# A change to a kernel

A Trainium2 kernel in raw Bass. Each change is traced through the code before it is run; then its result is given, and at the end why.

## The inputs

The reference program's inputs, by name, type and shape:

~~~text
x: float32 [32, 128, 128]
cond_256: float32 [32, 32]
L0_cond_Wq: float32 [128, 128]
L0_cond_Wk: float32 [128, 128]
L0_cond_Wv: float32 [128, 128]
L0_cond_Wo: float32 [128, 128]
L0_cond_g1w: float32 [128, 32]
L0_cond_g1b: float32 [128]
L0_cond_b1w: float32 [128, 32]
L0_cond_b1b: float32 [128]
L0_cond_g2w: float32 [128, 32]
L0_cond_g2b: float32 [128]
L0_cond_b2w: float32 [128, 32]
L0_cond_b2b: float32 [128]
L0_cond_gate_w: float32 [512, 128]
L0_cond_hid_w: float32 [512, 128]
L0_cond_out_w: float32 [128, 512]
~~~

## The kernel

This version passes the check below. Parts that the changes do not touch are left out, as marked.

~~~python
from contextlib import ExitStack
import concourse.bass as bass
from concourse import mybir
ALU = mybir.AluOpType
ACT = mybir.ActivationFunctionType
AX = mybir.AxisListType
F32 = mybir.dt.float32
F32R = mybir.dt.float32r
BF16 = mybir.dt.bfloat16
EPS = 1e-6
def bass_cond_transformer_block(
    nc: bass.Bass,
    x: bass.AP,
    cond: bass.AP,
    mod_w: bass.AP,
    mod_b: bass.AP,
    attn_w: bass.AP,
    ffn_in_w: bass.AP,
    ffn_out_w: bass.AP,
    out: bass.AP,
):
    L, B, D = x.shape
    DT = cond.shape[0]
    H = 16
    DH = D // H
    HC = ffn_out_w.shape[1]
    NB = 4
    G = B // NB
    W = NB * L
    HQ = 4
    CH = H // HQ
    NK = NB * CH
    NP = 4
    VW = 32
    PARTS = 3
    Q_PART = [0, 0, 0, 1, 1, 2]
    K_PART = [0, 1, 2, 0, 1, 0]
    ROWS = DH * len(Q_PART)
    RAW_ROWS = 96
    SHIFT = RAW_ROWS
    STK = 16 * 2 * len(Q_PART)
    SCALE = float(DH) ** -0.5
    assert D == 128 and L == 128 and W == 512 and B % (2 * NB) == 0 and H * DH == D and HC == 4
    PV_LAG = 2
    RAW_LAG = 4
    OT, TR4, NORM, TRO, OTC, WO = 5, 7, 8, 9, 10, 10
    X1, XT2, XN2, HI2 = 11, 16, 16, 17
    MS_SLOT, XT_SLOT, XN_SLOT, HI_SLOT = 2, 9, 10, 12
    V_SLOT, VC_SLOT, Q_SLOT, K_SLOT = 17, 18, 18, 19
    CT_SLOT, SHIFT_SLOT = 20, 21
    FFN_SLOT = 22
    LAST_SLOT = 30
    HALF = NB // 2
    ctx = ExitStack()
    with ctx:
        def sb(name, shape, dt=F32):
            return ctx.enter_context(nc.sbuf_tensor(name, shape, dt))
        def bank(name):
            return ctx.enter_context(nc.psum_tensor(name, [128, 512], F32))
        def sem(name):
            return ctx.enter_context(nc.semaphore(name))
# ... lines 62 to 75 left out
        x_s = sb("x_s", [L, B * D])
# ... lines 77 to 121 left out
        s_out = sem("s_out")
# ... lines 123 to 131 left out
        s_q, s_qhi, s_qrest, s_qmid, s_qlo = sem("s_q"), sem("s_qhi"), sem("s_qrest"), sem("s_qmid"), sem("s_qlo")
        s_k, s_khi, s_krest, s_kmid, s_klo = sem("s_k"), sem("s_khi"), sem("s_krest"), sem("s_kmid"), sem("s_klo")
        s_raw, s_max, s_maxT, s_shi, s_slo = sem("s_raw"), sem("s_max"), sem("s_maxT"), sem("s_shi"), sem("s_slo")
        s_score, s_exp, s_pv, s_ot, s_tr4, s_rden = (sem("s_score"), sem("s_exp"), sem("s_pv"), sem("s_ot"),
                                                     sem("s_tr4"), sem("s_rden"))
        s_o, s_oTp, s_oT, s_wo, s_x1 = sem("s_o"), sem("s_oTp"), sem("s_oT"), sem("s_wo"), sem("s_x1")
        s_ms2, s_inv2, s_xs2, s_xt2, s_xn2, s_hi2, s_lo2 = (sem("s_ms2"), sem("s_inv2"), sem("s_xs2"), sem("s_xt2"),
                                                            sem("s_xn2"), sem("s_hi2"), sem("s_lo2"))
        s_gate, s_up, s_tanh, s_gated, s_h, s_y, s_resid, s_fin = (
            sem("s_gate"), sem("s_up"), sem("s_tanh"), sem("s_gated"), sem("s_h"), sem("s_y"), sem("s_resid"),
            sem("s_fin"))
        def num(g):
            return g[0] * 2 + g[1]
        def plus(g, n):
            return (g[0] + (g[1] + n) // 2, (g[1] + n) % 2)
        def cols(g):
            return bass.ds(num(g) * W, W)
        def places(w):
            if isinstance(w[0], int):
                return {0: (HALF, NB), G: (0, HALF)}.get(num(w), (0, NB))
            return 0, NB
        def window_cols(w):
            p0, p1 = places(w)
            return bass.ds(num(w) * W + (p0 - HALF) * D, (p1 - p0) * D)
        def in_window(g, b):
            return (g[1] + (b >= HALF)) % 2, (b + HALF) % NB
        def run_steps(eng, step):
            step(None, None, (0, 0), None)
            step(None, (0, 0), (0, 1), None)
            step((0, 0), (0, 1), (1, 0), (0, 0))
            step((0, 1), (1, 0), (1, 1), (0, 1))
            with eng.Fori(1, G // 2 - 1) as i:
                for u in range(2):
                    step((i, u), plus((i, u), 1), plus((i, u), 2), (i, u))
            step((G // 2 - 1, 0), (G // 2 - 1, 1), None, (G // 2 - 1, 0))
            step((G // 2 - 1, 1), None, None, (G // 2 - 1, 1))
            step(None, None, None, (G // 2, 0))
        block = ctx.enter_context(nc.Block())
        @block.sync
        def _(sp):
            def ahead(value):
                return value if isinstance(value, int) else sp.compute_val(value)
            def stack_rows(g, n, dst, parts, part_of, part, ready):
                sp.wait_ge(ready, n)
                for r in range(len(part_of)):
                    if part_of[r] == part:
                        sp.dma_start(dst[g[1]][DH * r:DH * r + DH, :, :].rearrange("d h w -> d (h w)"),
                                     parts[:, part, :]).then_inc(s_stack[g[1]], 16)
            def step(c, b, a, w):
                if w is not None:
                    places_w = places(w)
                    width = (places_w[1] - places_w[0]) * D
                    w_at = ahead(num(w) * W + (places_w[0] - HALF) * D)
                    w_done = ahead(num(w) + 1)
                if c is not None:
                    scores_before, scores_done = ahead(NK * num(c)), ahead(NK * (num(c) + 1))
                if b is not None:
                    b_done = ahead(num(b) + 1)
                if a is not None:
                    a_done = ahead(num(a) + 1)
                if b is not None:
                    if c is not None:
                        sp.wait_ge(s_score, scores_before)
                    sp.wait_ge(s_shi, b_done)
                    sp.dma_start(qs[b[1]][SHIFT:SHIFT + 1, :, :].rearrange("d h w -> d (h w)"),
                                 shift[:, 0, :]).then_inc(s_shiftrow[b[1]], 16)
                    sp.wait_ge(s_slo, b_done)
                    sp.dma_start(qs[b[1]][SHIFT + 1:SHIFT + 2, :, :].rearrange("d h w -> d (h w)"),
                                 shift[:, 1, :]).then_inc(s_shiftrow[b[1]], 16)
                if a is not None:
                    if c is not None:
                        sp.wait_ge(s_score, scores_done)
                    else:
                        sp.wait_ge(s_zeroq[a[1]], 1)
                        sp.wait_ge(s_zerok[a[1]], 1)
                    stack_rows(a, a_done, qs, qp, Q_PART, 0, s_qhi)
                    stack_rows(a, a_done, qs, qp, Q_PART, 1, s_qmid)
                    stack_rows(a, a_done, ks, kp, K_PART, 0, s_khi)
                    stack_rows(a, a_done, ks, kp, K_PART, 1, s_kmid)
                    stack_rows(a, a_done, qs, qp, Q_PART, 2, s_qlo)
                    stack_rows(a, a_done, ks, kp, K_PART, 2, s_klo)
                if w is not None:
                    sp.wait_ge(s_fin, w_done)
                    sp.dma_start(out.rearrange("l b d -> l (b d)")[:, bass.ds(w_at, width)],
                                 x_s[:, bass.ds(w_at, width)]).then_inc(s_out, 16)
            x_cols = x.rearrange("l b d -> l (b d)")
            sp.dma_start(x_s[:, 0:W], x_cols[:, 0:W]).then_inc(s_x[0], 16)
            sp.dma_start(attn_w_s[:], attn_w).then_inc(s_attnw, 16)
            sp.dma_start(x_s[:, W:2 * W], x_cols[:, W:2 * W]).then_inc(s_x[1], 16)
            sp.dma_start(ffn_in_s[:], ffn_in_w).then_inc(s_ffnin, 16)
            sp.dma_start(ffn_out_s[:], ffn_out_w).then_inc(s_ffnout, 16)
            sp.dma_start(x_s[:, 2 * W:], x_cols[:, 2 * W:]).then_inc(s_xrest, 16)
            run_steps(sp, step)
            sp.wait_ge(s_out, 16 * (G + 1))
        @block.tensor
        def _(pe):
            def split_product(dst, w_hi, w_lo, v_hi, v_lo):
                pe.matmul(dst, w_hi, v_hi, start=True, stop=False)
                pe.matmul(dst, w_hi, v_lo, start=False, stop=False)
                return pe.matmul(dst, w_lo, v_hi, start=False, stop=True)
            def a_transpose(g, c):
                pe.wait_ge(s_xs1, num(g) + 1)
                if c is not None:
                    pe.wait_ge(s_o, NB * num(c) + 1)
                else:
                    pe.wait_ge(s_va, num(g))
                for b in range(NB):
                    mm = pe.transpose(tok[:, b * L:(b + 1) * L], xs1[:, b, :], ident[:])
                mm.then_inc(s_xt1, 1)
            def a_values(g, c):
                pe.wait_ge(s_xn1, NB * (num(g) + 1))
                if c is not None:
                    pe.wait_ge(s_o, NB * num(c) + 3)
                for b in range(NB):
                    mm = pe.matmul(tok[:, b * L:(b + 1) * L], xn1[:, b, :], attn_w_s[:, 2, :], start=True, stop=True)
                mm.then_inc(s_v, 1)
            def a_query(g, c):
                if c is not None:
                    pe.wait_ge(s_exp, NK * (num(c) + 1) - 1)
                else:
                    pe.wait_ge(s_qrest, num(g))
                pe.wait_ge(s_lo1, num(g) + 1)
                split_product(score[0][:], qk_hi[:, 0, :], qk_lo[:, 0, :], xn1_hi[:], xn1_lo[:]).then_inc(s_q, 1)
            def a_key(g, c):
                if c is not None:
                    pe.wait_ge(s_exp, NK * (num(c) + 1))
                else:
                    pe.wait_ge(s_krest, num(g))
                split_product(score[1][:], qk_hi[:, 1, :], qk_lo[:, 1, :], xn1_hi[:], xn1_lo[:]).then_inc(s_k, 1)
            def b_raw(g, c, k):
                b, ch = k // CH, k % CH
                if k == 0:
                    pe.wait_ge(s_stack[g[1]], STK * (g[0] + 1))
                    if c is not None:
                        pe.wait_ge(s_h, HC * num(c))
                if k >= 2:
                    pe.wait_ge(s_max, NK * num(g) + k - 1)
                for j in range(HQ):
                    h = ch * HQ + j
                    mm = pe.matmul(gate_up[k % 2][:, j * L:(j + 1) * L], qs[g[1]][0:RAW_ROWS, h, b * L:(b + 1) * L],
                                   ks[g[1]][0:RAW_ROWS, h, b * L:(b + 1) * L], start=True, stop=True)
                mm.then_inc(s_raw, 1)
            def b_maxT(g):
                pe.wait_ge(s_max, NK * (num(g) + 1))
                pe.transpose(gate_up[0][:, 0:L], nmax[:], ident[:]).then_inc(s_maxT, 1)
            def c_scores(g, k, first_a):
                b, ch = k // CH, k % CH
                if k == 0:
                    pe.wait_ge(s_shiftrow[g[1]], 32 * (g[0] + 1))
                    pe.wait_ge(s_exp, NK * num(g))
                    if first_a is not None:
                        pe.wait_ge(s_qrest, num(first_a))
                        pe.wait_ge(s_krest, num(first_a))
                if k >= 2:
                    pe.wait_ge(s_exp, NK * num(g) + k - 1)
                for j in range(HQ):
                    h = ch * HQ + j
                    mm = pe.matmul(score[k % 2][:, j * L:(j + 1) * L], ks[g[1]][:, h, b * L:(b + 1) * L],
                                   qs[g[1]][:, h, b * L:(b + 1) * L], start=True, stop=True)
                mm.then_inc(s_score, 1)
            def c_pv(g, k):
                b, ch = k // CH, k % CH
                if k == 0:
                    pe.wait_ge(s_va, num(g) + 1)
                    pe.wait_ge(s_ot, NB * num(g))
                    pe.wait_ge(s_fin, num(g))
                if ch == 0 and b >= 2:
                    pe.wait_ge(s_ot, NB * num(g) + b - 1)
                pe.wait_ge(s_exp, NK * num(g) + k + 1)
                for j in range(HQ):
                    h = ch * HQ + j
                    mm = pe.matmul(pv[b % 2][VW * j:VW * j + VW, ch * L:(ch + 1) * L], va[g[1]][:, b, h, :],
                                   p_s[:, k % NP, j * L:(j + 1) * L], start=True, stop=True)
                mm.then_inc(s_pv, 1)
            def c_tr4(g, b, a):
                pe.wait_ge(s_ot, NB * num(g) + b + 1)
                pe.wait_ge(s_o, NB * num(g) + b)
                if b == 0 and a is not None:
                    pe.wait_ge(s_va, num(a))
                if b == 1 and a is not None:
                    pe.wait_ge(s_xn1, NB * (num(a) + 1))
                if b == 3 and a is not None:
                    pe.wait_ge(s_va, num(a) + 1)
                for ch in range(CH):
                    mm = pe.transpose(tok[:, ch * 128:(ch + 1) * 128], ot_s[:, b % 2, ch * L:(ch + 1) * L], ident[:])
                mm.then_inc(s_tr4, 1)
            def c_tro(g, b):
                pe.wait_ge(s_o, NB * num(g) + b + 1)
                if b >= 2:
                    pe.wait_ge(s_xn2, NB * num(g) + b - 1)
                else:
                    pe.wait_ge(s_xn2, NB * num(g))
                pe.wait_ge(s_x1, NB * num(g) + b)
                pe.transpose(small[:, 0:L], o_s[:], ident[:]).then_inc(s_oTp, 1)
            def c_wo(g, b):
                pe.wait_ge(s_oT, NB * num(g) + b + 1)
                pe.matmul(small[:, L:2 * L], oT_s[:], attn_w_s[:, 3, :], start=True, stop=True).then_inc(s_wo, 1)
            def d_xt2(g, b):
                pe.wait_ge(s_xs2, NB * num(g) + b + 1)
                pe.wait_ge(s_x1, NB * num(g) + min(b + 2, NB))
                pe.transpose(small[:, 2 * L:3 * L], xs2[:, b, :], ident[:]).then_inc(s_xt2, 1)
            def d_gate_up(w, ch, b):
                if ch == 0:
                    if not (isinstance(w[0], int) and num(w) == G):
                        pe.wait_ge(s_lo2, NB * num(w) + HALF)
                    else:
                        pe.wait_ge(s_lo2, NB * G)
                    if b is not None:
                        pe.wait_ge(s_slo, num(b) + 1)
                        pe.wait_ge(s_max, NK * (num(b) + 1))
                    else:
                        pe.wait_ge(s_h, HC * num(w))
                else:
                    pe.wait_ge(s_gated, HC * num(w) + ch)
                p0, p1 = places(w)
                cs, ns = slice(ch * 128, ch * 128 + 128), slice(p0 * L, p1 * L)
                hi, lo = (x[:, w[1], p0:p1, :].rearrange("d b l -> d (b l)") for x in (xn2_hi, xn2_lo))
                split_product(gate_up[0][:, ns], ffn_hi[:, 0, cs], ffn_lo[:, 0, cs], hi, lo).then_inc(s_gate, 1)
                if ch > 0:
                    pe.wait_ge(s_h, HC * num(w) + ch)
                split_product(gate_up[1][:, ns], ffn_hi[:, 1, cs], ffn_lo[:, 1, cs], hi, lo).then_inc(s_up, 1)
            def d_out(w, ch, c):
                if ch == 0:
                    if c is not None:
                        pe.wait_ge(s_ot, NB * (num(c) + 1))
                    else:
                        pe.wait_ge(s_fin, num(w))
                pe.wait_ge(s_h, HC * num(w) + ch + 1)
                p0, p1 = places(w)
                for p in range(p0, p1):
                    mm = pe.matmul(ffn_y[:, p * D:(p + 1) * D], hT[:, ch % 2, p * L:(p + 1) * L], ffn_out_s[:, ch, :],
                                   start=(ch == 0 and p == p0), stop=(ch == HC - 1), skip_group_check=True)
                mm.then_inc(s_y, 1)
            def step(c, b, a, w):
                first_a = plus(c, 2) if c is not None and a is not None else ((G // 2, 0) if c is not None else None)
                for s in range(LAST_SLOT + 1):
                    if c is not None:
                        if s < NK:
                            c_scores(c, s, first_a)
                        if 0 <= s - PV_LAG < NK:
                            c_pv(c, s - PV_LAG)
                    if b is not None and 0 <= s - RAW_LAG < NK:
                        b_raw(b, c, s - RAW_LAG)
                    if a is not None and s == XT_SLOT:
                        a_transpose(a, c)
                    if a is not None and s == V_SLOT:
                        a_values(a, c)
                    for n in range(NB if c is not None else 0):
                        if s == 4 * n + TR4:
                            c_tr4(c, n, a)
                        if s == 4 * n + TRO:
                            c_tro(c, n)
                        if s == 4 * n + WO:
                            c_wo(c, n)
                        if s == 4 * n + XT2:
                            d_xt2(c, n)
                    if b is not None and s == CT_SLOT:
                        b_maxT(b)
                    if a is not None and s == Q_SLOT:
                        a_query(a, c)
                    if a is not None and s == K_SLOT:
                        a_key(a, c)
                    if w is not None and 0 <= s - FFN_SLOT < HC:
                        d_gate_up(w, s - FFN_SLOT, b)
                    if w is not None and 0 <= s - FFN_SLOT - 1 < HC:
                        d_out(w, s - FFN_SLOT - 1, c)
            pe.wait_ge(s_modw, 48)
            for i in range(4):
                mm = pe.matmul(small[:, i * B:(i + 1) * B], mod_w_s[:, i, :], cond_s[:], start=True, stop=True)
# ... lines 401 to 408 left out
        def _(act):
            def a_norm(g, c):
                act.wait_ge(s_xt1, num(g) + 1)
                act.wait_ge(s_v, num(g))
                act.wait_ge(s_lo1, num(g))
                for b in range(NB):
                    act.activation(xn1[:, b, :], tok[:, b * L:(b + 1) * L], ACT.Identity,
                                   scale=mod[:, 0, bass.ds(num(g) * NB + b, 1)],
                                   bias=mod[:, 1, bass.ds(num(g) * NB + b, 1)]).then_inc(s_xn1, 1)
            def a_values(g, c):
                act.wait_ge(s_v, num(g) + 1)
                if c is not None:
                    act.wait_ge(s_pv, NK * (num(c) + 1))
                act.activation(va[g[1]][:, :, :, 0:DH].rearrange("l b h d -> l (b h) d"),
                               tok[:].rearrange("l (n d) -> l n d", d=DH), ACT.Copy).then_inc(s_va, 1)
            def a_high(g, ready, src, dst, done):
                act.wait_ge(ready, num(g) + 1)
                before = plus(g, -1)
                if not (isinstance(g[0], int) and num(g) == 0):
                    act.wait_ge(s_stack[before[1]], STK * (before[0] + 1))
                act.activation(dst[:, 0, :], src[:], ACT.Copy).then_inc(done, 1)
            def a_middle(g, ready, rest, dst, done):
                act.wait_ge(ready, num(g) + 1)
                act.activation(dst[:, 1, :], rest[:], ACT.Copy).then_inc(done, 1)
            def c_exp(g, k):
                act.wait_ge(s_score, NK * num(g) + k + 1)
                if k == 0:
                    act.wait_ge(s_pv, NK * num(g))
                if k >= NP:
                    act.wait_ge(s_pv, NK * num(g) + k - NP + 1)
                act.activation(p_s[:, k % NP, :], score[k % 2][:], ACT.Exp, scale=SCALE).then_inc(s_exp, 1)
            def c_ot(g, b):
                act.wait_ge(s_pv, NK * num(g) + CH * (b + 1))
                if b >= 2:
                    act.wait_ge(s_tr4, NB * num(g) + b - 1)
                else:
                    act.wait_ge(s_tr4, NB * num(g))
                act.activation(ot_s[:, b % 2, :], pv[b % 2][:], ACT.Copy).then_inc(s_ot, 1)
            def c_oT(g, b):
                act.wait_ge(s_oTp, NB * num(g) + b + 1)
                act.wait_ge(s_wo, NB * num(g) + b)
                act.activation(oT_s[:], small[:, 0:L], ACT.Copy).then_inc(s_oT, 1)
            def d_norm(g, b):
                act.wait_ge(s_xt2, NB * num(g) + b + 1)
                act.wait_ge(s_lo2, NB * num(g))
                act.activation(xn2[:, b, :], small[:, 2 * L:3 * L], ACT.Identity,
                               scale=mod[:, 2, bass.ds(num(g) * NB + b, 1)],
                               bias=mod[:, 3, bass.ds(num(g) * NB + b, 1)]).then_inc(s_xn2, 1)
            def d_tanh(w, ch):
                act.wait_ge(s_gate, HC * num(w) + ch + 1)
                if ch < 2:
                    act.wait_ge(s_gated, HC * num(w))
                else:
                    act.wait_ge(s_gated, HC * num(w) + ch - 1)
                ns = slice(places(w)[0] * L, places(w)[1] * L)
                act.activation(th[:, ch % 2, ns], gate_up[0][:, ns], ACT.Tanh, scale=0.5).then_inc(s_tanh, 1)
            def step(c, b, a, w):
                for s in range(LAST_SLOT + 1):
                    for n in range(NB if c is not None else 0):
                        if s == 4 * n + OTC:
                            c_oT(c, n)
                    if c is not None and s < NK:
                        c_exp(c, s)
                    for n in range(NB if c is not None else 0):
                        if s == 4 * n + OT:
                            c_ot(c, n)
                        if s == 4 * n + XN2:
                            d_norm(c, n)
                    if a is not None and s == XN_SLOT:
                        a_norm(a, c)
                    if a is not None and s == VC_SLOT:
                        a_values(a, c)
                    if a is not None and s == Q_SLOT:
                        a_high(a, s_q, score[0], qp, s_qhi)
                    if a is not None and s == Q_SLOT + 1:
                        a_middle(a, s_qrest, q_rest, qp, s_qmid)
                    if a is not None and s == K_SLOT:
                        a_high(a, s_k, score[1], kp, s_khi)
                    if a is not None and s == K_SLOT + 1:
                        a_middle(a, s_krest, k_rest, kp, s_kmid)
                    if w is not None and 0 <= s - FFN_SLOT < HC:
                        d_tanh(w, s - FFN_SLOT)
            act.dma_start(mod_w_s[:], mod_w).then_inc(s_modw, 16)
            act.dma_start(cond_s[:], cond).then_inc(s_modw, 16)
            act.dma_start(mod_b_s[:], mod_b).then_inc(s_modw, 16)
# ... lines 494 to 502 left out
        def _(dve):
            def a_mean(g, c):
                if c is None:
                    dve.wait_ge(s_x[g[1]], 16)
                else:
                    dve.wait_ge(s_xrest, 16)
                dve.wait_ge(s_ms1, num(g))
                for b in range(NB):
                    xb = x_s[:, bass.ds(num(g) * W + b * D, D)]
                    dve.scalar_tensor_tensor(out=sqx[:, b, :], in0=xb, scalar=1.0 / D, in1=xb, op0=ALU.mult, op1=ALU.mult,
                                             accum_out=sq1[:, b:b + 1]).then_inc(s_sq1, 1)
                dve.wait_ge(s_sq1, NB * (num(g) + 1))
                dve.tensor_scalar(ms1[:], sq1[:], EPS, None, ALU.add).then_inc(s_ms1, 1)
            def a_hi(g):
                dve.wait_ge(s_xn1, NB * (num(g) + 1))
                dve.wait_ge(s_k, num(g))
                dve.wait_ge(s_lo1, num(g))
                dve.tensor_copy(xn1_hi[:], xn1[:].rearrange("d b l -> d (b l)")).then_inc(s_hi1, 1)
            def a_rest(g, src, parts, rest, high, lowest, done):
                dve.wait_ge(high, num(g) + 1)
                dve.wait_ge(lowest, num(g))
                dve.tensor_tensor(rest[:], src[:], parts[:, 0, :], ALU.subtract).then_inc(done, 1)
            def b_max(g, k):
                b, ch = k // CH, k % CH
                dve.wait_ge(s_raw, NK * num(g) + k + 1)
                if k == 0:
                    dve.wait_ge(s_maxT, num(g))
                heads = nmax[:, ch * HQ * NB:(ch + 1) * HQ * NB].rearrange("l (j b) -> l j b", b=NB)
                dve.tensor_reduce(heads[:, :, b], gate_up[k % 2][:].rearrange("l (j m) -> l j m", j=HQ),
                                  AX.X, ALU.max, negate=True).then_inc(s_max, 1)
            def b_shift(g):
                dve.wait_ge(s_maxT, num(g) + 1)
                before = plus(g, -1)
                if not (isinstance(g[0], int) and num(g) == 0):
                    dve.wait_ge(s_shiftrow[before[1]], 32 * (before[0] + 1))
                dve.tensor_copy(shift[:, 0, :], gate_up[0][0:H * NB, 0:L]).then_inc(s_shi, 1)
                dve.wait_ge(s_shi, num(g) + 1)
                dve.tensor_tensor(shift[:, 1, :], gate_up[0][0:H * NB, 0:L], shift[:, 0, :],
                                  ALU.subtract).then_inc(s_slo, 1)
            def c_norm(g, b):
                dve.wait_ge(s_tr4, NB * num(g) + b + 1)
                heads = tok[:].rearrange("l (h v) -> l h v", v=VW)
                dve.reciprocal(rden[:], heads[:, :, DH]).then_inc(s_rden, 1)
                dve.wait_ge(s_rden, NB * num(g) + b + 1)
                dve.wait_ge(s_oTp, NB * num(g) + b)
                dve.tensor_tensor(o_s[:].rearrange("l (h d) -> l h d", h=H), heads[:, :, 0:DH],
                                  rden[:].unsqueeze(2).to_broadcast([L, H, DH]), ALU.mult).then_inc(s_o, 1)
            def c_x1(g, b):
                dve.wait_ge(s_wo, NB * num(g) + b + 1)
                if b == 0:
                    dve.wait_ge(s_resid, 2 * num(g))
                dve.tensor_tensor(x1[:, b, :], small[:, L:2 * L], x_s[:, bass.ds(num(g) * W + b * D, D)],
                                  ALU.add).then_inc(s_x1, 1)
                dve.wait_ge(s_x1, NB * num(g) + b + 1)
                dve.wait_ge(s_ms2, NB * num(g))
                dve.tensor_tensor_reduce(sqx1[:, b, :], x1[:, b, :], x1[:, b, :], 1.0 / D, EPS, ALU.mult, ALU.add,
                                         ms2[:, b:b + 1]).then_inc(s_ms2, 1)
            def d_hi(g, b):
                dve.wait_ge(s_xn2, NB * num(g) + b + 1)
                if b == HALF:
                    dve.wait_ge(s_up, HC * num(g))
                    dve.wait_ge(s_lo2, NB * num(g) + HALF)
                u, p = in_window(g, b)
                dve.tensor_copy(xn2_hi[:, u, p, :], xn2[:, b, :]).then_inc(s_hi2, 1)
            def d_hidden(w, ch):
                ns = slice(places(w)[0] * L, places(w)[1] * L)
                dve.wait_ge(s_tanh, HC * num(w) + ch + 1)
                dve.wait_ge(s_h, HC * num(w) + ch)
                dve.scalar_tensor_tensor(out=gated[:, ns], in0=th[:, ch % 2, ns], scalar=1.0, in1=gate_up[0][:, ns],
                                         op0=ALU.add, op1=ALU.mult).then_inc(s_gated, 1)
                dve.wait_ge(s_up, HC * num(w) + ch + 1)
                dve.wait_ge(s_gated, HC * num(w) + ch + 1)
                if ch < 2:
                    dve.wait_ge(s_y, HC * num(w))
                else:
                    dve.wait_ge(s_y, HC * num(w) + ch - 1)
                dve.scalar_tensor_tensor(out=hT[:, ch % 2, ns], in0=gated[:, ns], scalar=0.5, in1=gate_up[1][:, ns],
                                         op0=ALU.mult, op1=ALU.mult).then_inc(s_h, 1)
            def d_final(w):
                p0, p1 = places(w)
                dve.wait_ge(s_y, HC * (num(w) + 1))
                if isinstance(w[0], int) and num(w) == G:
                    dve.wait_ge(s_resid, 2 * G)
                else:
                    dve.wait_ge(s_resid, 2 * num(w) + 1)
                dve.tensor_tensor(x_s[:, window_cols(w)], ffn_y[:, p0 * D:p1 * D],
                                  resid[:, w[1], p0:p1, :].rearrange("l b d -> l (b d)"), ALU.add).then_inc(s_fin, 1)
            def step(c, b, a, w):
                for s in range(LAST_SLOT + 1):
                    for n in range(NB if c is not None else 0):
                        if s == 4 * n + NORM:
                            c_norm(c, n)
                        if s == 4 * n + X1:
                            c_x1(c, n)
                        if s == 4 * n + HI2:
                            d_hi(c, n)
                    if b is not None and 0 <= s - RAW_LAG < NK:
                        b_max(b, s - RAW_LAG)
                    if a is not None and s == MS_SLOT:
                        a_mean(a, c)
                    if a is not None and s == HI_SLOT:
                        a_hi(a)
                    if b is not None and s == SHIFT_SLOT:
                        b_shift(b)
                    if a is not None and s == Q_SLOT:
                        a_rest(a, score[0], qp, q_rest, s_qhi, s_qlo, s_qrest)
                    if a is not None and s == K_SLOT:
                        a_rest(a, score[1], kp, k_rest, s_khi, s_klo, s_krest)
                    if w is not None and 0 <= s - FFN_SLOT < HC:
                        d_hidden(w, s - FFN_SLOT)
                    if w is not None and s == FFN_SLOT + HC + 1:
                        d_final(w)
            dve.memset(qs[0][:].bitcast(F32), 0.0).then_inc(s_zeroq[0], 1)
            dve.memset(ones[:], 1.0).then_inc(s_ones, 1)
            dve.wait_ge(s_modp, 1)
# ... lines 618 to 628 left out
        def _(pool):
            def a_inv(g):
                pool.wait_ge(s_ms1, num(g) + 1)
                pool.wait_ge(s_xs1, num(g))
                pool.tensor_tensor(inv1[:], ms1[:], mhalf[:], ALU.pow).then_inc(s_inv1, 1)
            def a_scale(g):
                pool.wait_ge(s_inv1, num(g) + 1)
                pool.wait_ge(s_xt1, num(g))
                pool.tensor_tensor(xs1[:], x_s[:, cols(g)].rearrange("l (b d) -> l b d", b=NB),
                                   inv1[:].unsqueeze(2).to_broadcast([L, NB, D]), ALU.mult).then_inc(s_xs1, 1)
            def a_lo(g):
                pool.wait_ge(s_hi1, num(g) + 1)
                pool.wait_ge(s_k, num(g))
                pool.tensor_tensor(xn1_lo[:], xn1[:].rearrange("d b l -> d (b l)"), xn1_hi[:].bitcast(F32),
                                   ALU.subtract).then_inc(s_lo1, 1)
            def a_lowest(g, rest, parts, mid, done):
                pool.wait_ge(mid, num(g) + 1)
                before = plus(g, -1)
                if not (isinstance(g[0], int) and num(g) == 0):
                    pool.wait_ge(s_stack[before[1]], STK * (before[0] + 1))
                pool.tensor_tensor(parts[:, 2, :], rest[:], parts[:, 1, :], ALU.subtract).then_inc(done, 1)
            def d_inv(g, b):
                pool.wait_ge(s_ms2, NB * num(g) + b + 1)
                pool.wait_ge(s_xs2, NB * num(g))
                pool.tensor_tensor(inv2[:, b:b + 1], ms2[:, b:b + 1], mhalf[:, 0:1], ALU.pow).then_inc(s_inv2, 1)
            def d_scale(g, b):
                pool.wait_ge(s_inv2, NB * num(g) + b + 1)
                pool.wait_ge(s_xt2, NB * num(g))
                pool.tensor_tensor(xs2[:, b, :], x1[:, b, :], inv2[:, b:b + 1].to_broadcast([L, D]),
                                   ALU.mult).then_inc(s_xs2, 1)
            def d_lo(g, b):
                pool.wait_ge(s_hi2, NB * num(g) + b + 1)
                if b == HALF:
                    pool.wait_ge(s_up, HC * num(g))
                u, p = in_window(g, b)
                pool.tensor_tensor(xn2_lo[:, u, p, :], xn2[:, b, :], xn2_hi[:, u, p, :].bitcast(F32),
                                   ALU.subtract).then_inc(s_lo2, 1)
            def d_resid(g, b):
                pool.wait_ge(s_x1, NB * num(g) + b + HALF)
                if b == HALF:
                    pool.wait_ge(s_fin, num(g))
                u, p = in_window(g, b)
                pool.tensor_tensor(resid[:, u, p:p + HALF, :], x1[:, b:b + HALF, :],
                                   x_s[:, bass.ds(num(g) * W + b * D, HALF * D)].rearrange("l (b d) -> l b d", b=HALF),
                                   ALU.add).then_inc(s_resid, 1)
            def step(c, b, a, w):
                for s in range(LAST_SLOT + 1):
                    for n in range(NB if c is not None else 0):
                        if s == 4 * n + X1:
                            d_inv(c, n)
                            d_scale(c, n)
                        if s == 4 * n + HI2:
                            d_lo(c, n)
                        if s == 4 * n + X1 + 2 and n % HALF == HALF - 1:
                            d_resid(c, n + 1 - HALF)
                    if a is not None and s == MS_SLOT:
                        a_inv(a)
                        a_scale(a)
                    if a is not None and s == HI_SLOT:
                        a_lo(a)
                    if a is not None and s == Q_SLOT:
                        a_lowest(a, q_rest, qp, s_qmid, s_qlo)
                    if a is not None and s == K_SLOT:
                        a_lowest(a, k_rest, kp, s_kmid, s_klo)
# ... lines 693 to 711 left out
def kernel(x, cond_256, L0_cond_Wq, L0_cond_Wk, L0_cond_Wv, L0_cond_Wo, L0_cond_g1w, L0_cond_g1b, L0_cond_b1w,
# ... lines 713 to 720 left out
    def dim_head(w):
        return w.reshape(heads, dim // heads, dim).transpose(1, 0, 2).reshape(dim, dim)
# ... lines 723 to 734 left out
    aps = [nc.dram_tensor(n, a.shape, mybir.dt.from_np(a.dtype), kind="ExternalInput").ap() for n, a in arrays.items()]
    batch, length, _ = x.shape
    out = nc.dram_tensor("out_y", (length, batch, dim), F32, kind="ExternalOutput").ap()
# ... lines 738 to 741 left out
~~~

## The check

Each version is built for the chip and then run in the instruction-level simulator with its race detector on. The run must end, and the outputs must be finite and agree with the reference within bounds. A version can fail by a data race, a semaphore race, a deadlock, NaN or inf, wrong values, a read of memory that it has not written, or a refusal by the build. The simulator fills memory that was never written with NaN and refuses most reads of bytes that still belong to an earlier tile.

## Change 1, to the kernel above

~~~diff
--- before.py
+++ after.py
@@ -48,8 +48,10 @@
     MS_SLOT, XT_SLOT, XN_SLOT, HI_SLOT = 2, 9, 10, 12
     V_SLOT, VC_SLOT, Q_SLOT, K_SLOT = 17, 18, 18, 19
     CT_SLOT, SHIFT_SLOT = 20, 21
-    FFN_SLOT = 22
-    LAST_SLOT = 30
+    FFN_SLOT = -2
+    FFN_LATE = 5
+    FIRST_SLOT, LAST_SLOT = -2, 22
+    SLOTS = LAST_SLOT - FIRST_SLOT + 1
     HALF = NB // 2
     ctx = ExitStack()
     with ctx:
@@ -156,16 +158,23 @@
         def in_window(g, b):
             return (g[1] + (b >= HALF)) % 2, (b + HALF) % NB
         def run_steps(eng, step):
+            last = (G // 2 - 1, 1)
+            step(None, None, None, (0, 0))
+            step(None, None, None, (0, 1))
             step(None, None, (0, 0), None)
-            step(None, (0, 0), (0, 1), None)
-            step((0, 0), (0, 1), (1, 0), (0, 0))
-            step((0, 1), (1, 0), (1, 1), (0, 1))
+            step(None, (0, 0), (0, 1), (1, 0))
+            step((0, 0), (0, 1), (1, 0), (1, 1))
             with eng.Fori(1, G // 2 - 1) as i:
                 for u in range(2):
-                    step((i, u), plus((i, u), 1), plus((i, u), 2), (i, u))
-            step((G // 2 - 1, 0), (G // 2 - 1, 1), None, (G // 2 - 1, 0))
-            step((G // 2 - 1, 1), None, None, (G // 2 - 1, 1))
-            step(None, None, None, (G // 2, 0))
+                    step(plus((i, u), -1), (i, u), plus((i, u), 1), plus((i, u), 2))
+            step(plus(last, -2), plus(last, -1), last, None)
+            step(plus(last, -1), last, None, None)
+            step(last, None, None, None, late=(G // 2, 0))
+        def in_slot(p, c, s):
+            return ([] if p is None else [(p, s + SLOTS)]) + ([] if c is None else [(c, s)])
+        def windows(p, c, late):
+            return ([(p, FFN_SLOT)] if p is not None else []) + (
+                [(late, FFN_LATE)] if late is not None else [])
         block = ctx.enter_context(nc.Block())
         @block.sync
         def _(sp):
@@ -177,18 +186,21 @@
                     if part_of[r] == part:
                         sp.dma_start(dst[g[1]][DH * r:DH * r + DH, :, :].rearrange("d h w -> d (h w)"),
                                      parts[:, part, :]).then_inc(s_stack[g[1]], 16)
-            def step(c, b, a, w):
-                if w is not None:
-                    places_w = places(w)
-                    width = (places_w[1] - places_w[0]) * D
-                    w_at = ahead(num(w) * W + (places_w[0] - HALF) * D)
-                    w_done = ahead(num(w) + 1)
+            def step(p, c, b, a, late=None):
+                stores = []
+                for w, _ in windows(p, c, late):
+                    p0, p1 = places(w)
+                    stores.append((ahead(num(w) * W + (p0 - HALF) * D), (p1 - p0) * D, ahead(num(w) + 1)))
                 if c is not None:
                     scores_before, scores_done = ahead(NK * num(c)), ahead(NK * (num(c) + 1))
                 if b is not None:
                     b_done = ahead(num(b) + 1)
                 if a is not None:
                     a_done = ahead(num(a) + 1)
+                for at, width, done in stores:
+                    sp.wait_ge(s_fin, done)
+                    sp.dma_start(out.rearrange("l b d -> l (b d)")[:, bass.ds(at, width)],
+                                 x_s[:, bass.ds(at, width)]).then_inc(s_out, 16)
                 if b is not None:
                     if c is not None:
                         sp.wait_ge(s_score, scores_before)
@@ -210,10 +222,6 @@
                     stack_rows(a, a_done, ks, kp, K_PART, 1, s_kmid)
                     stack_rows(a, a_done, qs, qp, Q_PART, 2, s_qlo)
                     stack_rows(a, a_done, ks, kp, K_PART, 2, s_klo)
-                if w is not None:
-                    sp.wait_ge(s_fin, w_done)
-                    sp.dma_start(out.rearrange("l b d -> l (b d)")[:, bass.ds(w_at, width)],
-                                 x_s[:, bass.ds(w_at, width)]).then_inc(s_out, 16)
             x_cols = x.rearrange("l b d -> l (b d)")
             sp.dma_start(x_s[:, 0:W], x_cols[:, 0:W]).then_inc(s_x[0], 16)
             sp.dma_start(attn_w_s[:], attn_w).then_inc(s_attnw, 16)
@@ -258,12 +266,12 @@
                 else:
                     pe.wait_ge(s_krest, num(g))
                 split_product(score[1][:], qk_hi[:, 1, :], qk_lo[:, 1, :], xn1_hi[:], xn1_lo[:]).then_inc(s_k, 1)
-            def b_raw(g, c, k):
+            def b_raw(g, p, k):
                 b, ch = k // CH, k % CH
                 if k == 0:
                     pe.wait_ge(s_stack[g[1]], STK * (g[0] + 1))
-                    if c is not None:
-                        pe.wait_ge(s_h, HC * num(c))
+                    if p is not None:
+                        pe.wait_ge(s_h, HC * (num(p) + 1))
                 if k >= 2:
                     pe.wait_ge(s_max, NK * num(g) + k - 1)
                 for j in range(HQ):
@@ -274,14 +282,14 @@
             def b_maxT(g):
                 pe.wait_ge(s_max, NK * (num(g) + 1))
                 pe.transpose(gate_up[0][:, 0:L], nmax[:], ident[:]).then_inc(s_maxT, 1)
-            def c_scores(g, k, first_a):
+            def c_scores(g, k):
                 b, ch = k // CH, k % CH
                 if k == 0:
                     pe.wait_ge(s_shiftrow[g[1]], 32 * (g[0] + 1))
                     pe.wait_ge(s_exp, NK * num(g))
-                    if first_a is not None:
-                        pe.wait_ge(s_qrest, num(first_a))
-                        pe.wait_ge(s_krest, num(first_a))
+                    ready = min(num(g) + 2, G) if isinstance(g[0], int) else num(g) + 2
+                    pe.wait_ge(s_qrest, ready)
+                    pe.wait_ge(s_krest, ready)
                 if k >= 2:
                     pe.wait_ge(s_exp, NK * num(g) + k - 1)
                 for j in range(HQ):
@@ -289,12 +297,13 @@
                     mm = pe.matmul(score[k % 2][:, j * L:(j + 1) * L], ks[g[1]][:, h, b * L:(b + 1) * L],
                                    qs[g[1]][:, h, b * L:(b + 1) * L], start=True, stop=True)
                 mm.then_inc(s_score, 1)
-            def c_pv(g, k):
+            def c_pv(g, p, k):
                 b, ch = k // CH, k % CH
                 if k == 0:
                     pe.wait_ge(s_va, num(g) + 1)
                     pe.wait_ge(s_ot, NB * num(g))
-                    pe.wait_ge(s_fin, num(g))
+                if k == CH and p is not None:
+                    pe.wait_ge(s_fin, num(p) + 1)
                 if ch == 0 and b >= 2:
                     pe.wait_ge(s_ot, NB * num(g) + b - 1)
                 pe.wait_ge(s_exp, NK * num(g) + k + 1)
@@ -330,17 +339,17 @@
                 pe.wait_ge(s_xs2, NB * num(g) + b + 1)
                 pe.wait_ge(s_x1, NB * num(g) + min(b + 2, NB))
                 pe.transpose(small[:, 2 * L:3 * L], xs2[:, b, :], ident[:]).then_inc(s_xt2, 1)
-            def d_gate_up(w, ch, b):
+            def d_gate_up(w, c, ch):
                 if ch == 0:
-                    if not (isinstance(w[0], int) and num(w) == G):
+                    if isinstance(w[0], int):
+                        pe.wait_ge(s_lo2, min(NB * num(w) + HALF, NB * G))
+                        b_done = min(num(w) + 2, G)
+                    else:
                         pe.wait_ge(s_lo2, NB * num(w) + HALF)
-                    else:
-                        pe.wait_ge(s_lo2, NB * G)
-                    if b is not None:
-                        pe.wait_ge(s_slo, num(b) + 1)
-                        pe.wait_ge(s_max, NK * (num(b) + 1))
-                    else:
-                        pe.wait_ge(s_h, HC * num(w))
+                        b_done = num(w) + 2
+                    pe.wait_ge(s_slo, b_done)
+                    pe.wait_ge(s_max, NK * b_done)
+                    pe.wait_ge(s_h, HC * num(w))
                 else:
                     pe.wait_ge(s_gated, HC * num(w) + ch)
                 p0, p1 = places(w)
@@ -350,51 +359,49 @@
                 if ch > 0:
                     pe.wait_ge(s_h, HC * num(w) + ch)
                 split_product(gate_up[1][:, ns], ffn_hi[:, 1, cs], ffn_lo[:, 1, cs], hi, lo).then_inc(s_up, 1)
-            def d_out(w, ch, c):
+            def d_out(w, ch):
                 if ch == 0:
-                    if c is not None:
-                        pe.wait_ge(s_ot, NB * (num(c) + 1))
-                    else:
-                        pe.wait_ge(s_fin, num(w))
+                    pe.wait_ge(s_ot, min(NB * (num(w) + 1), NB * G) if isinstance(w[0], int) else NB * (num(w) + 1))
+                    pe.wait_ge(s_fin, num(w))
                 pe.wait_ge(s_h, HC * num(w) + ch + 1)
                 p0, p1 = places(w)
                 for p in range(p0, p1):
                     mm = pe.matmul(ffn_y[:, p * D:(p + 1) * D], hT[:, ch % 2, p * L:(p + 1) * L], ffn_out_s[:, ch, :],
                                    start=(ch == 0 and p == p0), stop=(ch == HC - 1), skip_group_check=True)
                 mm.then_inc(s_y, 1)
-            def step(c, b, a, w):
-                first_a = plus(c, 2) if c is not None and a is not None else ((G // 2, 0) if c is not None else None)
-                for s in range(LAST_SLOT + 1):
-                    if c is not None:
-                        if s < NK:
-                            c_scores(c, s, first_a)
-                        if 0 <= s - PV_LAG < NK:
-                            c_pv(c, s - PV_LAG)
+            def step(p, c, b, a, late=None):
+                for s in range(FIRST_SLOT, LAST_SLOT + 1):
+                    if c is not None and 0 <= s < NK:
+                        c_scores(c, s)
+                    if c is not None and 0 <= s - PV_LAG < NK:
+                        c_pv(c, p, s - PV_LAG)
                     if b is not None and 0 <= s - RAW_LAG < NK:
-                        b_raw(b, c, s - RAW_LAG)
+                        b_raw(b, p, s - RAW_LAG)
                     if a is not None and s == XT_SLOT:
                         a_transpose(a, c)
                     if a is not None and s == V_SLOT:
                         a_values(a, c)
-                    for n in range(NB if c is not None else 0):
-                        if s == 4 * n + TR4:
-                            c_tr4(c, n, a)
-                        if s == 4 * n + TRO:
-                            c_tro(c, n)
-                        if s == 4 * n + WO:
-                            c_wo(c, n)
-                        if s == 4 * n + XT2:
-                            d_xt2(c, n)
+                    for g, at in in_slot(p, c, s):
+                        for n in range(NB):
+                            if at == 4 * n + TR4:
+                                c_tr4(g, n, a)
+                            if at == 4 * n + TRO:
+                                c_tro(g, n)
+                            if at == 4 * n + WO:
+                                c_wo(g, n)
+                            if at == 4 * n + XT2:
+                                d_xt2(g, n)
                     if b is not None and s == CT_SLOT:
                         b_maxT(b)
                     if a is not None and s == Q_SLOT:
                         a_query(a, c)
                     if a is not None and s == K_SLOT:
                         a_key(a, c)
-                    if w is not None and 0 <= s - FFN_SLOT < HC:
-                        d_gate_up(w, s - FFN_SLOT, b)
-                    if w is not None and 0 <= s - FFN_SLOT - 1 < HC:
-                        d_out(w, s - FFN_SLOT - 1, c)
+                    for w, first in windows(p, c, late):
+                        if 0 <= s - first < HC:
+                            d_gate_up(w, c, s - first)
+                        if 0 <= s - first - 1 < HC:
+                            d_out(w, s - first - 1)
             pe.wait_ge(s_modw, 48)
             for i in range(4):
                 mm = pe.matmul(small[:, i * B:(i + 1) * B], mod_w_s[:, i, :], cond_s[:], start=True, stop=True)
@@ -462,18 +469,20 @@
                     act.wait_ge(s_gated, HC * num(w) + ch - 1)
                 ns = slice(places(w)[0] * L, places(w)[1] * L)
                 act.activation(th[:, ch % 2, ns], gate_up[0][:, ns], ACT.Tanh, scale=0.5).then_inc(s_tanh, 1)
-            def step(c, b, a, w):
-                for s in range(LAST_SLOT + 1):
-                    for n in range(NB if c is not None else 0):
-                        if s == 4 * n + OTC:
-                            c_oT(c, n)
-                    if c is not None and s < NK:
+            def step(p, c, b, a, late=None):
+                for s in range(FIRST_SLOT, LAST_SLOT + 1):
+                    for g, at in in_slot(p, c, s):
+                        for n in range(NB):
+                            if at == 4 * n + OTC:
+                                c_oT(g, n)
+                    if c is not None and 0 <= s < NK:
                         c_exp(c, s)
-                    for n in range(NB if c is not None else 0):
-                        if s == 4 * n + OT:
-                            c_ot(c, n)
-                        if s == 4 * n + XN2:
-                            d_norm(c, n)
+                    for g, at in in_slot(p, c, s):
+                        for n in range(NB):
+                            if at == 4 * n + OT:
+                                c_ot(g, n)
+                            if at == 4 * n + XN2:
+                                d_norm(g, n)
                     if a is not None and s == XN_SLOT:
                         a_norm(a, c)
                     if a is not None and s == VC_SLOT:
@@ -486,8 +495,9 @@
                         a_high(a, s_k, score[1], kp, s_khi)
                     if a is not None and s == K_SLOT + 1:
                         a_middle(a, s_krest, k_rest, kp, s_kmid)
-                    if w is not None and 0 <= s - FFN_SLOT < HC:
-                        d_tanh(w, s - FFN_SLOT)
+                    for w, first in windows(p, c, late):
+                        if 0 <= s - first < HC:
+                            d_tanh(w, s - first)
             act.dma_start(mod_w_s[:], mod_w).then_inc(s_modw, 16)
             act.dma_start(cond_s[:], cond).then_inc(s_modw, 16)
             act.dma_start(mod_b_s[:], mod_b).then_inc(s_modw, 16)
@@ -587,15 +597,16 @@
                     dve.wait_ge(s_resid, 2 * num(w) + 1)
                 dve.tensor_tensor(x_s[:, window_cols(w)], ffn_y[:, p0 * D:p1 * D],
                                   resid[:, w[1], p0:p1, :].rearrange("l b d -> l (b d)"), ALU.add).then_inc(s_fin, 1)
-            def step(c, b, a, w):
-                for s in range(LAST_SLOT + 1):
-                    for n in range(NB if c is not None else 0):
-                        if s == 4 * n + NORM:
-                            c_norm(c, n)
-                        if s == 4 * n + X1:
-                            c_x1(c, n)
-                        if s == 4 * n + HI2:
-                            d_hi(c, n)
+            def step(p, c, b, a, late=None):
+                for s in range(FIRST_SLOT, LAST_SLOT + 1):
+                    for g, at in in_slot(p, c, s):
+                        for n in range(NB):
+                            if at == 4 * n + NORM:
+                                c_norm(g, n)
+                            if at == 4 * n + X1:
+                                c_x1(g, n)
+                            if at == 4 * n + HI2:
+                                d_hi(g, n)
                     if b is not None and 0 <= s - RAW_LAG < NK:
                         b_max(b, s - RAW_LAG)
                     if a is not None and s == MS_SLOT:
@@ -608,10 +619,11 @@
                         a_rest(a, score[0], qp, q_rest, s_qhi, s_qlo, s_qrest)
                     if a is not None and s == K_SLOT:
                         a_rest(a, score[1], kp, k_rest, s_khi, s_klo, s_krest)
-                    if w is not None and 0 <= s - FFN_SLOT < HC:
-                        d_hidden(w, s - FFN_SLOT)
-                    if w is not None and s == FFN_SLOT + HC + 1:
-                        d_final(w)
+                    for w, first in windows(p, c, late):
+                        if 0 <= s - first < HC:
+                            d_hidden(w, s - first)
+                        if s == first + HC:
+                            d_final(w)
             dve.memset(qs[0][:].bitcast(F32), 0.0).then_inc(s_zeroq[0], 1)
             dve.memset(ones[:], 1.0).then_inc(s_ones, 1)
             dve.wait_ge(s_modp, 1)
@@ -671,16 +683,17 @@
                 pool.tensor_tensor(resid[:, u, p:p + HALF, :], x1[:, b:b + HALF, :],
                                    x_s[:, bass.ds(num(g) * W + b * D, HALF * D)].rearrange("l (b d) -> l b d", b=HALF),
                                    ALU.add).then_inc(s_resid, 1)
-            def step(c, b, a, w):
-                for s in range(LAST_SLOT + 1):
-                    for n in range(NB if c is not None else 0):
-                        if s == 4 * n + X1:
-                            d_inv(c, n)
-                            d_scale(c, n)
-                        if s == 4 * n + HI2:
-                            d_lo(c, n)
-                        if s == 4 * n + X1 + 2 and n % HALF == HALF - 1:
-                            d_resid(c, n + 1 - HALF)
+            def step(p, c, b, a, late=None):
+                for s in range(FIRST_SLOT, LAST_SLOT + 1):
+                    for g, at in in_slot(p, c, s):
+                        for n in range(NB):
+                            if at == 4 * n + X1:
+                                d_inv(g, n)
+                                d_scale(g, n)
+                            if at == 4 * n + HI2:
+                                d_lo(g, n)
+                            if at == 4 * n + X1 + 2 and n % HALF == HALF - 1:
+                                d_resid(g, n + 1 - HALF)
                     if a is not None and s == MS_SLOT:
                         a_inv(a)
                         a_scale(a)
~~~

### Trace

1. Hunks in order.
   - Constants: `FFN_SLOT = -2`, `FFN_LATE = 5`, slots -2..22, `SLOTS` = 25.
   - `run_steps`: new schedule of (p, c, b, a, late). `in_slot` and `windows` are new.
   - sync: the stores move to the front of the step (`s_fin`, `s_out`).
   - tensor: `b_raw` waits on `s_h` for p; `c_scores` gets a computed `ready`; `c_pv` moves its `s_fin` wait to k == CH; `d_gate_up` and `d_out` get new wait values; new step loop.
   - scalar, vector, gpsimd: step loops over `in_slot`; `d_final` moves to `first + HC`.
   - No buffer, bank or shape changes.

2. Schedule by hand.
   - Opening: a = 0; a = 1; b = 0; then (c,b,a) = (0,1,2); then (p,c,b,a) = (0,1,2,3).
   - Fori i=1, u=0 gives p=(0,1), c=(1,0), b=(1,1), a=(2,0), or numbers 1,2,3,4.
   - The last loop trip has c = G-3 and a = G-1. The tail is (G-3, G-2, G-1, none), (G-2, G-1, none, none), (G-1) with late G.
   - Every group meets a, b, c and p once. The windows are 0..G-1 plus G, so `s_out` reaches 16*(G+1).

3. Slot carry. p is seen at `s + 25`, so s=-2 is 23. The per-group slots are OT 5..17, TR4 7..19, NORM 8..20, TRO 9..21, WO 10..22, OTC 10..22, X1 11,15,19,23, XT2 and XN2 16,20,24,28, HI2 17,21,25,29, residual 17 and 25. Carried work therefore is X1(3) at -2, XT2 and XN2 at -1 and 3, HI2 at 0 and 4, and the residual at 0. No item falls outside 0..47 or repeats.

4. Early groups. a=0 and a=1 run with c None. Are `tok` and the score banks safe between them? `a_transpose` waits `s_va` ≥ num(g), and `a_query` and `a_key` wait `s_qrest` and `s_krest` ≥ num(g), so the second group waits for the first. `qp` and `kp` reuse waits `s_stack[before]`. Both parities pass `s_zeroq` and `s_zerok` in SP.

5. `c_scores` wait: `ready` = num(c)+2. At c=0, a_rest has run for 0 and 1, giving 2. At c=2 the step before ran a=3, giving 4. At c=G-2 and G-1 `min` gives G. These are reachable and cover all score-bank reads by `a_rest`, which itself waits for `a_high`.

6. Gate/up banks. Window w=p begins at slot -2 after the previous step's b = p+1. `b_done` = num(w)+2 counts that b's `s_slo` and `NK * b_done` its reductions, so neither `gate_up` bank is still read. For w = G-1 and G the value is capped at G, the total. Next, `b_raw` at slot 4 waits `HC * (num(p) + 1)`, met by the hidden stage at DVE slots -2..1. At c=0, b=1 p is None, so does anything keep `b_raw` off `b_shift(0)`'s read of `gate_up[0]`? `c_scores(0)` earlier in PE waits `s_shiftrow`, whose DMA follows `s_slo`. Closed.

7. Bank `small`. `d_xt2(2)` (s=-1) and `d_xt2(3)` (s=3) write the same columns, and the latter names no `s_xn2` wait. Can it overrun `d_norm(2)`? DVE `d_hi(2)` at slot 0 waits `s_xn2` for group b=2, and its later `d_hidden` of ch 2 and 3 feeds `s_h`. PE `d_out` ch 3 at slot 2 waits `s_h` = 4(w+1) before slot 3. DVE is strict FIFO per the Trainium skill's TensorE page, and the wait sits ahead of those instructions, so the order holds. `d_xt2(2)` waits `s_x1` at 4, clearing `c_x1(3)`; `c_tro(3)` already waited two `s_xn2` counts. The next `c_tro(0)` waits `NB * num(g)`.

8. xn2 split halves. Window w reads places 0,1 from group w-1 and 2,3 from group w; `s_lo2` ≥ 4w+2 covers both. `d_hi(p,2)` and `d_lo(p,2)` write the other parity at slot 0 after `s_up` ≥ 4p, i.e. window p-1. That window ran a step earlier, so the buffer is free and the wait is met without needing window p.

9. Residual and x_s. `d_resid(p,2)` waits `s_fin` ≥ p, met at DVE slot 2 one step earlier. `d_final(p)` waits `s_resid` ≥ 2p+1, met by Pool slot 17 of the earlier step. It writes the second half of group p-1 and the first half of p, both already read by their residual sums. `c_x1(c,0)` waits `s_resid` ≥ 2c, reached at Pool slot 0.

10. Attention bank. The old `c_pv` waited `s_fin` at k = 0, protecting both pv banks; now only k == CH = 4, the first write of `pv[1]`, waits for window p. `d_out` waits `s_ot` ≥ 4(w+1) before it overwrites. The aliasing of `ffn_y` lies in left-out lines. If it is `pv[1]`, as the moved wait indicates, `pv[0]` writes at k=0..3 need only `s_ot`, which is kept. If it were `pv[0]`, slots 3 to 5 would conflict with `d_final`. This remains the one open item.

11. Circular waits near the boundary.
    - PE -2 needs earlier-step counts. ACT -2 tanh follows gate.
    - DVE -2 runs `c_x1(3)` on `s_wo` from PE slot 22, then hidden ch 0.
    - PE -1 runs `d_xt2(2)`, gate ch 1, out ch 0. ACT -1 runs `d_norm(2)`, then tanh ch 1.
    - PE 0 runs scores 0 before gate ch 2; ACT 0 runs exp 0 before tanh ch 2. The order is the same on both.
    - DVE 2 needs out ch 3, at PE 2. PE 6 needs `s_fin`, from DVE 2.
    - SP's store needs the same `s_fin`, ahead of shift rows that are only ready after DVE slot 21.
    No cycle appears.

12. Late window: slots 5..8, out 6..9, final 9. `s_lo2` = 4G is met at slot 4, `s_fin` = G at slot 2, `s_resid` = 2G at slot 0. `places` gives 0..2, so the store covers the last half group. SP waits G, then G+1.

13. Expressions. p=(i-1,1) gives an x_s offset of 512-256 at i=1, within bounds. `compute_val` handles non-int values as before, and `min` is used only on ints.

14. Weighing. The counts agree on first, middle and last trips, and no printed line leaves a conflict. The riskiest new access is `c_pv` on `pv[0]` during window p, closed by `s_ot` with the `s_fin` wait at k == CH, provided `ffn_y` is the other bank. The forecast is a pass; the remaining danger is a PSUM bank conflict there.

Verdict before the run: it passes the check (chance of passing: 83 in 100).

### Result

The version passed the check.

## Why change 1 passed

A near version deadlocked:

~~~text
DeadlockException: Deadlock detected!
simulate(): machine quiescent with 6 timeline(s) still parked — deadlock:
  Core 0: PE waits for PL, PL waits for DVE, DVE waits for ACT, ACT waits for PE.
  The program has branches, so an instruction said to be still to come may never run.
  Core 0: PE is stuck at I-2712 (EventSemaphore, just before kernel.py:237): s_lo2 (Sem168) is 29 and must be >= 30. PL I-5385 (TensorTensor, kernel.py:676) would add 1, but PL is stuck at it; 2 more instructions would add to it.
[cut]
~~~

From that version to this one:

~~~diff
--- before.py
+++ after.py
@@ -50,5 +50,5 @@
     CT_SLOT, SHIFT_SLOT = 20, 21
     FFN_SLOT = -2
-    FFN_LATE = 19
+    FFN_LATE = 5
     FIRST_SLOT, LAST_SLOT = -2, 22
     SLOTS = LAST_SLOT - FIRST_SLOT + 1
@@ -169,10 +169,10 @@
                     step(plus((i, u), -1), (i, u), plus((i, u), 1), plus((i, u), 2))
             step(plus(last, -2), plus(last, -1), last, None)
-            step(plus(last, -1), last, None, None, late=last)
+            step(plus(last, -1), last, None, None)
             step(last, None, None, None, late=(G // 2, 0))
         def in_slot(p, c, s):
             return ([] if p is None else [(p, s + SLOTS)]) + ([] if c is None else [(c, s)])
         def windows(p, c, late):
-            return ([(p, FFN_SLOT)] if p is not None and c is not None else []) + (
+            return ([(p, FFN_SLOT)] if p is not None else []) + (
                 [(late, FFN_LATE)] if late is not None else [])
         block = ctx.enter_context(nc.Block())
~~~

The place that could most easily break is window `last`: `d_gate_up` needs `s_lo2` at `NB * num(w) + HALF`, and each engine walks its slots in program order. The 30 in the message fits 4·7+2, so w is group 7 and G is 8; 29 is seven full groups plus `d_lo` for b=0.

In the near version that window is `late=last` at slot 19, in the step where `last` is c. But `d_lo` and `d_hi` for b=1 sit at 4·1+17 = 21, and `d_xt2` for b=1 at 20, behind the PE wait. The message names the ring PE, PL, DVE, ACT. Its DVE and ACT waits are cut; likely DVE stands in slot 19's `d_hidden` on `s_tanh`, ahead of `d_hi`, and ACT in `d_tanh` on `s_gate`.

Here `windows` gives every p a window at slot -2. By then the step before has passed slot 21 for that group, so 30 is reachable. The remaining window G runs at `FFN_LATE = 5`, after `d_lo` for b=3 at slot 29-25 = 4, so 32 is reachable too.

The rule comes from the code and the message: a wait must not be placed ahead of work that its own increment needs.

On a chip. No chip run of this version is shown, and a pass in the simulator leaves that open.

The trace in hindsight. The forecast was right. Step 11's "PE -2 needs earlier-step counts" decides it, with step 3's HI2 slots (17, 21, 25, 29) and step 12's late window: `s_lo2` at 4G from slot 4, used at slot 5. Recounted: carry 25, carried slots -2 to 4, `d_final` at 2 and 9, pv wait at slot 6, store counts G and G+1. Step 11 does not spell out that b=1 reaches `d_lo` at 21 of the step before.

Step 10 rested on left-out lines: that `ffn_y` shares a bank with `pv[1]` is a guess from the moved wait. The pass settles, for the simulator only, that no data race or wrong value appears there; the check does not list PSUM bank collisions.

To carry over. When a pipeline's stage is moved to another slot or step, compare the slot of each wait with the slot of the last increment it needs, on every engine that increment passes through, including the epilogue steps.
